# A change to a kernel

A Trainium2 kernel in raw Bass for eight cores. Each change is traced through the code before it is run; then its result is given, and at the end why.

## The kernel

This version passes the check below. Parts that the changes do not touch are left out, as marked.

~~~python
import numpy as np
import ml_dtypes
from contextlib import ExitStack
import concourse.bass as bass
import concourse.mybir as mybir
from concourse.bass_utils import run_bass_kernel_spmd
F32 = mybir.dt.float32
BF16 = mybir.dt.bfloat16
AF = mybir.ActivationFunctionType
ALU = mybir.AluOpType
BFNP = ml_dtypes.bfloat16
D = 1024
S = 4096
NT = 8
NC = 8
H = 16
HD = 64
# ... lines 18 to 20 left out
NJ = 32
EPS = 1e-5
class Kern:
    def __init__(self, nc, stack):
# ... lines 25 to 28 left out
        self.wloads = [0] * 33
        E = stack.enter_context
        self.xT = nc.dram_tensor("xT", [D, S], F32, kind="ExternalInput")
        self.outT = nc.dram_tensor("outT", [D, S], F32, kind="ExternalOutput")
# ... lines 33 to 39 stand in the diff
        di = {}
# ... lines 41 to 47 stand in the diff
        ]:
            di[name] = nc.dram_tensor(name, shape, F32, kind="ExternalInput")
        for name, shape in [("COSR", [128, S]), ("SINR", [128, S]),
                            ("SEL2", [2, 128]), ("TRIM", [128, 128])]:
            di[name] = nc.dram_tensor(name, shape, BF16, kind="ExternalInput")
        self.di = di
        self.xnt = [E(nc.sbuf_tensor(f"xnt{t}", [128, S], BF16)) for t in range(NT)]
# ... lines 55 to 67 stand in the diff
        return self.sems[name]
    def wsem(self, i):
        return self.sem(f"w_loaded{i}")
def feat(dram, c0, width=512):
    return dram[:, c0:c0 + width].rearrange("(t p) s -> p t s", p=128)
def chunked(buf, width=512):
    return buf[:, :].rearrange("p (t s) -> p t s", s=width)
def stage_end(k):
    k.stage += 1
    done = k.sem("stage_done")
    nc = k.nc
    nc.tensor.drain().then_inc(done, 1)
    nc.scalar.drain().then_inc(done, 1)
    nc.vector.drain().then_inc(done, 1)
    nc.gpsimd.drain().then_inc(done, 1)
    nc.sync.drain().then_inc(done, 1)
    nc.tensor.wait_ge(done, 5 * k.stage)
    nc.scalar.wait_ge(done, 5 * k.stage)
    nc.vector.wait_ge(done, 5 * k.stage)
    nc.gpsimd.wait_ge(done, 5 * k.stage)
    nc.sync.wait_ge(done, 5 * k.stage)
def const_sp(k):
    q = k.nc.sync
# ... lines 91 to 104 stand in the diff
    t = k.nc.tensor
    r_mean, r_var, r_rstd = rows
    t.wait_ge(k.sem("ln_cast"), i + 1)
    for f in range(NT):
        t.matmul(pst[0:1, :], k.ones_c16[:, :], xb[:, f * 512:(f + 1) * 512],
                 start=(f == 0), stop=(f == NT - 1))
    t.wait_ge(k.sem("ln_square"), i + 1)
    for f in range(NT):
        ins = t.matmul(pst[32:33, :], k.ones_c16[:, :], xsq[:, f * 512:(f + 1) * 512],
                       start=(f == 0), stop=(f == NT - 1))
    ins.then_inc(k.sem("ln_sums"), 1)
    t.wait_ge(k.sem("ln_rows"), i + 1)
    t.matmul(pbm[:, :], k.ones_rf[:, :], r_mean[:, :], start=True, stop=True)
    t.wait_ge(k.sem("ln_rstd"), i + 1)
    t.matmul(pbr[:, :], k.ones_rf[:, :], r_rstd[:, :],
             start=True, stop=True).then_inc(k.sem("ln_bcast"), 1)
def ln_act(k, i, src, xsq, rows):
    a = k.nc.scalar
    r_mean, r_var, r_rstd = rows
    a.activation(xsq[:, :], src[:, :], AF.Square).then_inc(k.sem("ln_square"), 1)
    a.wait_ge(k.sem("ln_rows"), i + 1)
    a.activation(r_rstd[:, :], r_var[:, :], AF.Ln)
    a.drain()
    a.activation(r_rstd[:, :], r_rstd[:, :], AF.Exp, scale=-0.5).then_inc(k.sem("ln_rstd"), 1)
def ln_dve(k, i, src, xb, pst, pbm, pbr, rows, c0):
    v = k.nc.vector
    r_mean, r_var, r_rstd = rows
    v.drain()
    v.tensor_copy(xb[:, :], src[:, :]).then_inc(k.sem("ln_cast"), 1)
    v.wait_ge(k.sem("ln_sums"), i + 1)
    v.tensor_single_scalar(r_mean[:, :], pst[0:1, :], 1.0 / D, ALU.mult)
    v.tensor_scalar(r_var[:, :], pst[32:33, :], 1.0 / D, EPS, op0=ALU.mult, op1=ALU.add)
    v.drain()
    v.tensor_tensor(r_rstd[:, :], r_mean[:, :], r_mean[:, :], ALU.mult)
    v.drain()
    v.tensor_tensor(r_var[:, :], r_var[:, :], r_rstd[:, :],
                    ALU.subtract).then_inc(k.sem("ln_rows"), 1)
    v.wait_ge(k.sem("ln_bcast"), i + 1)
    for f in range(NT):
        fs = slice(f * 512, (f + 1) * 512)
        v.tensor_tensor(xb[:, fs], src[:, fs], pbm[:, :], ALU.subtract)
    v.drain()
    for f in range(NT):
        ins = v.tensor_tensor(k.xnt[f][:, c0:c0 + 512], xb[:, f * 512:(f + 1) * 512],
                              pbr[:, :], ALU.mult)
    ins.then_inc(k.sem("ln_done"), 1)
def ln0_sp(k, m):
    q = k.nc.sync
    for ch in range(8):
        b = ch % 2
        if ch >= 2:
            q.wait_ge(k.sem("ln_done"), ch - 1)
        q.dma_start(chunked(m["xf"][b]), feat(k.xT, ch * 512)).then_inc(k.sem(f"x_in{b}"), 16)
def ln0_pe(k, m):
    k.nc.tensor.wait_ge(k.sem("ones_set"), 1)
    for ch in range(8):
# ... lines 161 to 163 left out
    for ch in range(8):
# ... lines 165 to 168 left out
    for ch in range(8):
# ... lines 170 to 173 left out
def ln0(k):
    nc = k.nc
    with ExitStack() as p:
        E = p.enter_context
        m = {
            "xf": [E(nc.sbuf_tensor(f"p0_xf{i}", [128, NT * 512], F32)) for i in range(2)],
            "xb": [E(nc.sbuf_tensor(f"p0_xb{i}", [128, NT * 512], BF16)) for i in range(2)],
            "xsq": [E(nc.sbuf_tensor(f"p0_xsq{i}", [128, NT * 512], BF16)) for i in range(2)],
            "rows": [(E(nc.sbuf_tensor(f"p0_rm{i}", [1, 512], F32)),
                      E(nc.sbuf_tensor(f"p0_rv{i}", [1, 512], F32)),
                      E(nc.sbuf_tensor(f"p0_rs{i}", [1, 512], F32))) for i in range(2)],
            "pst": [E(nc.psum_tensor(f"p0_pstats{i}", [33, 512], F32)) for i in range(2)],
            "pbm": [E(nc.psum_tensor(f"p0_pbm{i}", [128, 512], F32)) for i in range(2)],
# ... lines 187 to 193 stand in the diff
        ln0_act(k, m)
        ln0_dve(k, m)
    stage_end(k)
# ... lines 197 to 208 stand in the diff
        for tt in range(NT):
            sl = slice((ch * 8 + tt) * 128, (ch * 8 + tt) * 128 + 128)
            for half in range(2):
                n = (ch * 8 + tt) * 2 + half
                hs = slice(half * 512, half * 512 + 512)
                if n >= 2:
                    t.wait_ge(k.sem("k_acted"), n - 1)
                for kt in range(NT):
                    if n == 0:
                        t.wait_ge(k.wsem(kt), k.wloads[kt])
                    t.matmul(m["ppk"][half][:, :], k.xnt[kt][:, sl], m["wka"][kt][:, hs],
                             start=(kt == 0), stop=False)
                if n == 0:
                    t.wait_ge(k.wsem(16), k.wloads[16])
# ... lines 223 to 226 left out
                for kt in range(NT):
                    if n == 0:
                        t.wait_ge(k.wsem(8 + kt), k.wloads[8 + kt])
                    t.matmul(m["ppv"][half][:, :], k.xnt[kt][:, sl], m["wva"][kt][:, hs],
                             start=(kt == 0), stop=False)
                if n == 0:
                    t.wait_ge(k.wsem(17), k.wloads[17])
# ... lines 234 to 237 left out
        for dt in range(NT):
            for eh in range(2):
# ... lines 240 to 242 left out
                for tt in range(NT):
                    ins = t.matmul(m["pkv"][eh][:, :],
# ... lines 245 to 247 left out
                ins.then_inc(k.sem("pkv_full"), 1)
        for tt in range(NT):
            for eh in range(2):
                ins = t.matmul(m["pks"][eh][:, :], k.ones_c16[:, :],
# ... lines 252 to 260 left out
def kv_dve(k, m):
    v = k.nc.vector
    for ch in range(4):
        if ch > 0:
            v.wait_ge(k.sem("kbuf_used"), ch)
        for tt in range(NT):
            for half in range(2):
                n = (ch * 8 + tt) * 2 + half
                hs = slice(half * 512, half * 512 + 512)
# ... lines 270 to 281 left out
        for dt in range(NT):
            for eh in range(2):
# ... lines 284 to 289 left out
                else:
                    if dt == 0 and eh == 0:
                        v.drain()
                    v.tensor_tensor(m["KV32"][dt][:, es], m["KV32"][dt][:, es],
                                    m["pkv"][eh][:, :], ALU.add).then_inc(k.sem("kv_added"), 1)
    v.wait_ge(k.sem("kbuf_used"), 4)
    v.drain()
    v.tensor_single_scalar(m["r_ks"][:, 0:512], m["pks"][0][:, :], 1e-6, ALU.add)
    v.tensor_single_scalar(m["r_ks"][:, 512:1024], m["pks"][1][:, :], 1e-6, ALU.add)
    v.drain()
# ... lines 300 to 313 left out
def kv(k, m):
    nc = k.nc
    with ExitStack() as pa:
        E = pa.enter_context
# ... lines 318 to 327 left out
        m["ppk"] = [E(nc.psum_tensor(f"ppk{i}", [128, 512], F32)) for i in range(2)]
        m["ppv"] = [E(nc.psum_tensor(f"ppv{i}", [128, 512], F32)) for i in range(2)]
        m["pkv"] = [E(nc.psum_tensor(f"pkv{i}", [128, 512], F32)) for i in range(2)]
        m["pks"] = [E(nc.psum_tensor(f"pks{i}", [1, 512], F32)) for i in range(2)]
        kv_pool(k, m)
        kv_pe(k, m)
        kv_act(k, m)
        kv_dve(k, m)
# ... lines 336 to 341 stand in the diff
    for t in range(NT):
        load_w(k, 8 + t, m["woa"][t][:, :], k.di["WoaT"][t * 128:(t + 1) * 128, :])
def ctx_sp(k, m):
    q = k.nc.sync
    for ch in range(8):
        if ch > 0:
            q.wait_ge(k.sem("x1_summed"), ch)
        q.dma_start(chunked(m["xf"]), feat(k.xT, ch * 512)).then_inc(k.sem("res_in"), 16)
        q.wait_ge(k.sem("x1_summed"), ch + 1)
        q.dma_start(feat(k.scr1, ch * 512), chunked(m["x1f"])).then_inc(k.sem("res_out"), 16)
# ... lines 352 to 357 stand in the diff
            n = ch * NT + ot
            os_ = slice(ot * 128, ot * 128 + 128)
            if n >= 2:
                t.wait_ge(k.sem("q_acted"), n - 1)
            for kt in range(NT):
                if n == 0:
                    t.wait_ge(k.wsem(kt), k.wloads[kt])
                t.matmul(m["ppa"][ot % 2][:, :], m["wqa"][kt][:, os_], k.xnt[kt][:, cols],
# ... lines 366 to 372 stand in the diff
            ins = t.matmul(m["pst"][0:1, :], m["ksumT"][:, dt:dt + 1], m["qch"][dt][:, :],
                           start=(dt == 0), stop=(dt == NT - 1))
        ins.then_inc(k.sem("z_full"), 1)
        for et in range(NT):
# ... lines 377 to 379 left out
            for dt in range(NT):
                ins = t.matmul(m["ppb"][et % 2][:, :],
                               m["KV16"][dt][:, et * 128:et * 128 + 128], m["qch"][dt][:, :],
                               start=(dt == 0), stop=(dt == NT - 1))
# ... lines 384 to 390 stand in the diff
            os_ = slice(ot * 128, ot * 128 + 128)
            if ot >= 2:
                t.wait_ge(k.sem("o_scaled"), n - 1)
            elif ch > 0:
                t.wait_ge(k.sem("ln_done"), 8 + ch)
            for et in range(NT):
                if n == 0:
# ... lines 398 to 407 stand in the diff
        for ot in range(NT):
            n = ch * NT + ot
            a.wait_ge(k.sem("q_min"), n + 1)
# ... lines 411 to 420 stand in the diff
            tm = m["tm"][n % 2]
            v.wait_ge(k.sem("ppa_full"), n + 1)
            v.drain()
            v.tensor_single_scalar(tm[:, :], m["ppa"][ot % 2][:, :], 0.0,
                                   ALU.min).then_inc(k.sem("q_min"), 1)
            v.wait_ge(k.sem("q_exp"), n + 1)
            v.scalar_tensor_tensor(m["qch"][ot][:, :], m["ppa"][ot % 2][:, :], 0.0, tm[:, :],
                                   op0=ALU.max, op1=ALU.add).then_inc(k.sem("q_acted"), 1)
        v.wait_ge(k.sem("z_full"), ch + 1)
        v.tensor_copy(r_z[:, :], m["pst"][0:1, :])
        v.drain()
        v.reciprocal(r_rz[:, :], r_z[:, :])
        v.tensor_copy(m["r_z16"][:, :], r_z[:, :]).then_inc(k.sem("z_recip"), 1)
# ... lines 434 to 438 left out
        v.tensor_copy(m["zbs"][:, :], m["pzb"][:, :])
        if ch > 0:
            v.wait_ge(k.sem("res_out"), 16 * ch)
        v.drain()
        for ot in range(NT):
            osl = slice(ot * 512, ot * 512 + 512)
            v.wait_ge(k.sem("ppt_full"), ch * NT + ot + 1)
            v.tensor_tensor(m["x1f"][:, osl], m["ppt"][ot % 2][:, :], m["zbs"][:, :],
                            ALU.mult).then_inc(k.sem("o_scaled"), 1)
        v.wait_ge(k.sem("res_in"), 16 * (ch + 1))
# ... lines 449 to 455 stand in the diff
    with ExitStack() as pb:
        E = pb.enter_context
        m["wqa"] = [E(nc.sbuf_tensor(f"wqa{t}", [128, D], BF16)) for t in range(NT)]
        m["wqa_b"] = E(nc.sbuf_tensor("wqa_b", [1, D], BF16))
        m["woa"] = [E(nc.sbuf_tensor(f"woa{t}", [128, D], BF16)) for t in range(NT)]
        m["qch"] = [E(nc.sbuf_tensor(f"qch{t}", [128, 512], BF16)) for t in range(NT)]
        m["cch"] = [E(nc.sbuf_tensor(f"cch{t}", [128, 512], BF16)) for t in range(NT)]
        m["xf"] = E(nc.sbuf_tensor("p1_xf", [128, NT * 512], F32))
        m["x1f"] = E(nc.sbuf_tensor("p1_x1f", [128, NT * 512], F32))
        m["xb"] = E(nc.sbuf_tensor("p1_xb", [128, NT * 512], BF16))
# ... lines 466 to 471 stand in the diff
        m["ppt"] = [E(nc.psum_tensor(f"ppt{i}", [128, 512], F32)) for i in range(2)]
        m["pzb"] = E(nc.psum_tensor("pzb", [128, 512], F32))
        m["pst"] = E(nc.psum_tensor("p1_pstats", [33, 512], F32))
# ... lines 475 to 479 left out
    stage_end(k)
def linear_attention(k):
    nc = k.nc
    with ExitStack() as outer:
        E = outer.enter_context
        m = {
            "KV16": [E(nc.sbuf_tensor(f"KV16_{t}", [128, D], BF16)) for t in range(NT)],
            "ksumT": E(nc.sbuf_tensor("ksumT", [128, NT], BF16)),
# ... lines 488 to 637 stand in the diff
    for t in range(NT):
        load_w(k, t, m["wkb"][t][:, :], k.di["Wkb"][t * 128:(t + 1) * 128, :])
        load_w(k, 8 + t, m["wvb"][t][:, :], k.di["Wvb"][t * 128:(t + 1) * 128, :])
    for t in range(NT):
        load_w(k, 16 + t, m["wqp"][t][:, :], k.di["Wqb_perm"][t * 128:(t + 1) * 128, :])
    g.dma_start(m["vdec0"][:, :], k.di["Vdec"][0:128, :]).then_inc(k.sem("dec_in"), 16)
    g.dma_start(m["vdec1"][:, :], k.di["Vdec"][128:192, :]).then_inc(k.sem("dec_in"), 16)
    g.dma_start(m["kp0"][:, :], k.di["KDpos"][0:128, :]).then_inc(k.sem("dec_in"), 16)
    g.dma_start(m["kp1"][:, :], k.di["KDpos"][128:192, :]).then_inc(k.sem("dec_in"), 16)
    g.dma_start(m["kn0"][:, :], k.di["KDneg"][0:128, :]).then_inc(k.sem("dec_in"), 16)
    g.dma_start(m["kn1"][:, :], k.di["KDneg"][128:192, :]).then_inc(k.sem("dec_in"), 16)
def zq_sp(k, m):
    q = k.nc.sync
    q.dma_start(m["cosr"][:, :], k.di["COSR"][:, :]).then_inc(k.sem("rope_in"), 16)
    q.dma_start(m["sinr"][:, :], k.di["SINR"][:, :]).then_inc(k.sem("rope_in"), 16)
    q.wait_ge(k.sem("rope_in"), 32)
def zq_pe(k, m):
    t = k.nc.tensor
    p8 = m["p8"]
    for ch in range(8):
        cols = slice(ch * 512, ch * 512 + 512)
        if ch > 0:
            t.wait_ge(k.sem("q_copied"), ch)
        for kt in range(NT):
            if ch == 0:
                t.wait_ge(k.wsem(kt), k.wloads[kt])
            t.matmul(p8[0][:, :], m["wkb"][kt][:, 0:128], k.xnt[kt][:, cols],
                     start=(kt == 0), stop=(kt == NT - 1))
        for kt in range(NT):
            t.matmul(p8[1][0:64, :], m["wkb"][kt][:, 128:192], k.xnt[kt][:, cols],
                     start=(kt == 0), stop=(kt == NT - 1))
        for kt in range(NT):
            if ch == 0:
                t.wait_ge(k.wsem(8 + kt), k.wloads[8 + kt])
            t.matmul(p8[2][:, :], m["wvb"][kt][:, 0:128], k.xnt[kt][:, cols],
                     start=(kt == 0), stop=(kt == NT - 1))
        for kt in range(NT):
            ins = t.matmul(p8[3][0:64, :], m["wvb"][kt][:, 128:192], k.xnt[kt][:, cols],
                           start=(kt == 0), stop=(kt == NT - 1))
        ins.then_inc(k.sem("z_full_b"), 1)
        t.wait_ge(k.sem("z_copied"), ch + 1)
        for ot in range(NT):
            for kt in range(NT):
                if ch == 0 and ot == 0:
                    t.wait_ge(k.wsem(16 + kt), k.wloads[16 + kt])
                ins = t.matmul(p8[ot][:, :], m["wqp"][kt][:, ot * 128:ot * 128 + 128],
                               k.xnt[kt][:, cols], start=(kt == 0), stop=(kt == NT - 1))
        ins.then_inc(k.sem("q_full"), 1)
def zq_dve(k, m):
    v = k.nc.vector
    p8 = m["p8"]
    for ch in range(8):
        cols = slice(ch * 512, ch * 512 + 512)
# ... lines 691 to 696 left out
        for ot in range(NT):
# ... lines 698 to 702 left out
def zq(k, m):
    nc = k.nc
    with ExitStack() as bb:
        E = bb.enter_context
# ... lines 707 to 711 left out
        m["wvb"] = [E(nc.sbuf_tensor(f"wvb{t}", [128, VR], BF16)) for t in range(NT)]
        m["wqp"] = [E(nc.sbuf_tensor(f"wqp{t}", [128, D], BF16)) for t in range(NT)]
        m["p8"] = [E(nc.psum_tensor(f"p8_{i}", [128, 512], F32)) for i in range(8)]
# ... lines 715 to 728 left out
def attn_pe(k, m):
    t_ = k.nc.tensor
    psc, expb, vpair, kpair = m["psc"], m["expb"], m["vpair"], m["kpair"]
    def values(g):
# ... lines 733 to 736 left out
        c0 = first_col(c, t)
# ... lines 738 to 749 left out
    for p in range(8):
# ... lines 751 to 753 left out
        for ch in range(8):
            cols = slice(ch * 512, ch * 512 + 512)
# ... lines 756 to 776 left out
        for i, (c, t) in enumerate(TILES):
            g = p * NTL + i
            b = g % 2
            c0 = first_col(c, t)
            tsl = slice(t * 128, t * 128 + 128)
            if i >= 2:
                t_.wait_ge(k.sem("e_done"), g - 1)
            t_.matmul(psc[b][:, c0:512], kpair[0:64, tsl],
                      k.xnt[p][0:64, c * 512 + c0:(c + 1) * 512],
                      start=True, stop=True, tile_position=(0, 0))
            t_.matmul(psc[b][:, 512 + c0:1024], kpair[64:128, tsl],
                      k.xnt[p][64:128, c * 512 + c0:(c + 1) * 512],
                      start=True, stop=True, tile_position=(64, 0)).then_inc(k.sem("s_full"), 1)
            if i > 0:
                values(g - 1)
        values(p * NTL + NTL - 1)
# ... lines 793 to 799 stand in the diff
        r = m["rd"][tail % 2]
        a.wait_ge(k.sem("y_added"), p * NTL + 2 * (c + 1) * (c + 2))
        if tail >= 2:
            a.wait_ge(k.sem(f"rd_out{tail % 2}"), 32 * (tail // 2))
        a.activation(ln0[:, :], py0[64:65, :], AF.Ln)
        a.activation(ln1[:, :], py1[64:65, :], AF.Ln)
        a.drain()
        a.activation(r[:, 0:512], ln0[:, :], AF.Exp, scale=-1.0)
        a.activation(r[:, 512:1024], ln1[:, :], AF.Exp,
                     scale=-1.0).then_inc(k.sem("y_recip"), 1)
    for p in range(8):
        for i, (c, t) in enumerate(TILES):
            g = p * NTL + i
            b = g % 2
            c0 = first_col(c, t)
# ... lines 815 to 817 left out
            if not masked(c, t):
                a.activation(expb[b][:, :], psc[b][:, :], AF.Exp,
                             scale=0.125).then_inc(k.sem("e_done"), 1)
            else:
                a.activation(expb[b][:, c0:512], psc[b][:, c0:512], AF.Exp, scale=0.125)
                a.activation(expb[b][:, 512 + c0:1024], psc[b][:, 512 + c0:1024], AF.Exp,
                             scale=0.125).then_inc(k.sem("e_done"), 1)
# ... lines 825 to 832 left out
def attn_dve(k, m):
# ... lines 834 to 836 left out
    def rope_q(p):
        x = k.xnt[p]
        v.drain()
        swap_halves(v, m["qB"], x)
        v.drain()
# ... lines 842 to 858 left out
    for p in range(8):
# ... lines 860 to 863 left out
        for ch in range(8):
            cols = slice(ch * 512, ch * 512 + 512)
# ... lines 866 to 874 left out
        v.tensor_tensor(m["kpair"][:, :], m["kpair"][:, :], m["kB"][:, :],
                        ALU.add).then_inc(k.sem("k_roped"), 1)
# ... lines 877 to 881 left out
        for i, (c, t) in enumerate(TILES):
            g = p * NTL + i
            b = g % 2
            c0 = first_col(c, t)
            if masked(c, t):
# ... lines 887 to 889 left out
                v.tensor_tensor(expb[b][:, 512 + c0:512 + c0 + 128],
                                expb[b][:, 512 + c0:512 + c0 + 128], trim[:, :],
                                ALU.mult).then_inc(k.sem("mask_done"), 1)
# ... lines 893 to 895 left out
def attn_sp(k, m):
    q = k.nc.sync
    q.dma_start(m["trim"][:, :], k.di["TRIM"][:, :]).then_inc(k.sem("trim_in"), 16)
# ... lines 899 to 913 left out
    q.wait_ge(k.sem("rd_out0"), 32 * 32)
    q.wait_ge(k.sem("rd_out1"), 32 * 32)
def attn(k, m):
# ... lines 917 to 922 stand in the diff
        m["qB"] = E(nc.sbuf_tensor("qropeB", [128, S], BF16))
        m["vpair"] = E(nc.sbuf_tensor("vpair", [128, 32 * 130], BF16))
        m["expb"] = [E(nc.sbuf_tensor(f"expb{i}", [128, 1024], BF16)) for i in range(2)]
        m["ybuf"] = [E(nc.sbuf_tensor(f"ybuf{i}", [64, 512], BF16)) for i in range(2)]
        m["rd"] = [E(nc.sbuf_tensor(f"r_d01_{i}", [1, 1024], BF16)) for i in range(2)]
        m["kpair"] = E(nc.sbuf_tensor("kpair", [128, S], BF16))
        m["trim"] = E(nc.sbuf_tensor("trim", [128, 128], BF16))
        m["psc"] = [E(nc.psum_tensor(f"psc{i}", [128, 1024], F32)) for i in range(2)]
        m["pys"] = [[E(nc.psum_tensor(f"py{s_}{h_}", [65, 512], F32)) for h_ in range(2)]
# ... lines 932 to 940 left out
def proj_sp(k, m):
    q = k.nc.sync
    q.dma_start(m["sel2"][:, :], k.di["SEL2"][:, :]).then_inc(k.sem("sel_in"), 16)
    def load_y(ch):
        b = ch % 2
        cols = slice(ch * 512, ch * 512 + 512)
        if ch >= 2:
            q.wait_ge(k.sem("p_full"), NT * (ch - 1))
        q.dma_start(chunked(m["ybT"][b]), feat(k.yscr, ch * 512)).then_inc(k.sem(f"yb_in{b}"), 16)
# ... lines 950 to 953 left out
    for ch in range(8):
# ... lines 955 to 958 left out
        q.dma_start(chunked(m["xf"]), feat(k.scr2, ch * 512)).then_inc(k.sem("p_res_in"), 16)
        q.wait_ge(k.sem("x3_summed"), NT * (ch + 1))
        q.dma_start(feat(k.scr3, ch * 512), chunked(m["x3f"])).then_inc(k.sem("x3_out"), 16)
    q.wait_ge(k.sem("x3_out"), 16 * 8)
def proj_pe(k, m):
# ... lines 964 to 969 left out
        for kt in range(NT):
# ... lines 971 to 976 left out
    bcast(0)
    for ch in range(8):
        if ch + 1 < 8:
# ... lines 980 to 986 stand in the diff
            for kt in range(NT):
                if ch == 0 and ot == 0:
                    t.wait_ge(k.wsem(kt), k.wloads[kt])
                ins = t.matmul(m["pr"][ot % 2][:, :], m["wpr"][kt][:, ot * 128:ot * 128 + 128],
# ... lines 991 to 1001 stand in the diff
        b = ch % 2
        v.wait_ge(k.sem(f"yb_in{b}"), 32 * (ch // 2 + 1))
        for kt in range(NT):
            ks = slice(kt * 512, kt * 512 + 512)
            v.wait_ge(k.sem("bc_full"), ch * NT + kt + 1)
            v.tensor_tensor(m["ybT"][b][:, ks], m["ybT"][b][:, ks], m["pbc"][kt % 2][:, :],
                            ALU.mult).then_inc(k.sem("y_normed"), 1)
    normalise(0)
    for ch in range(8):
# ... lines 1011 to 1014 left out
            v.wait_ge(k.sem("x3_out"), 16 * ch)
        for ot in range(NT):
            osl = slice(ot * 512, ot * 512 + 512)
# ... lines 1018 to 1024 stand in the diff
    with ExitStack() as p3:
# ... lines 1026 to 1031 stand in the diff
            "xf": E(nc.sbuf_tensor("p3_xf", [128, NT * 512], F32)),
            "x3f": E(nc.sbuf_tensor("p3_x3f", [128, NT * 512], F32)),
            "xb": E(nc.sbuf_tensor("p3_xb", [128, NT * 512], BF16)),
            "xsq": E(nc.sbuf_tensor("p3_xsq", [128, NT * 512], BF16)),
            "pr": [E(nc.psum_tensor(f"pr{i}", [128, 512], F32)) for i in range(2)],
            "pb": [E(nc.psum_tensor(f"pb{i}", [128, 512], F32)) for i in range(2)],
            "pbc": [E(nc.psum_tensor(f"pbc{i}", [128, 512], F32)) for i in range(2)],
            "pst": E(nc.psum_tensor("pst3", [33, 512], F32)),
# ... lines 1040 to 1046 left out
def softmax_attention(k):
    nc = k.nc
    with ExitStack() as outer:
        E = outer.enter_context
        m = {
# ... lines 1052 to 1056 left out
            "sinr": E(nc.sbuf_tensor("sinr", [128, S], BF16)),
# ... lines 1058 to 1065 left out
def build_program():
    nc = bass.Bass("TRN2", target_bir_lowering=False)
    with ExitStack() as stack:
# ... lines 1069 to 1079 stand in the diff
    x = g("L0_attn_a_x")
    xT = np.ascontiguousarray(x.transpose(0, 2, 1))
    shared = {}
    shared["WqaT"] = np.ascontiguousarray(
        np.concatenate([g("L0_attn_a_Wq").T, g("L0_attn_a_bq")[None, :]], axis=0))
    shared["WkaT"] = np.ascontiguousarray(
        np.concatenate([g("L0_attn_a_Wk").T, g("L0_attn_a_bk")[None, :]], axis=0))
    shared["WvaT"] = np.ascontiguousarray(
# ... lines 1088 to 1096 stand in the diff
        base = (h // 2) * 128 + (h % 2) * 64
        for j in range(FF):
            perm[base + j] = h * HD + 2 * j
            perm[base + 32 + j] = h * HD + 2 * j + 1
    shared["Wqb_perm"] = np.ascontiguousarray(g("L0_attn_b_Wq")[:, perm])
    shared["Wkb"] = g("L0_attn_b_Wk")
    shared["Wvb"] = g("L0_attn_b_Wv")
    kd = g("L0_attn_b_key_decoder")
    br_, bi_ = kd[..., 0], kd[..., 1]
    KDpos = np.zeros((VR, D), np.float32)
    KDneg = np.zeros((VR, D), np.float32)
# ... lines 1108 to 1121 left out
    half = HD // 2
# ... lines 1123 to 1138 left out
def kernel(**inputs):
    xT, shared = _host_prep(inputs)
# ... lines 1141 to 1145 left out
~~~

## The check

Each version is built for the chip and then run in the instruction-level simulator with its race detector on. The run must end, and the outputs must be finite and agree with the reference within bounds. A version can fail by a data race, a semaphore race, a deadlock, NaN or inf, wrong values, a read of memory that it has not written, or a refusal by the build. The simulator fills memory that was never written with NaN and refuses most reads of bytes that still belong to an earlier tile. The race detector takes semaphore waits and drains, with what follows from them, as order. Queue order serves between TensorE's matmuls and transposes, except in the row-tile case below; on another engine it does not order a compute instruction's write after an earlier compute instruction's read, whatever the distance. It also counts as data races, when nothing orders them, two engines on one PSUM bank and 32-partition quadrant, reads included; two matmuls from different row tiles of one tiling mode into one bank and quadrant; and two Pool instructions in which different Q7 cores both read or both write the same 16 partitions, the cores being counted from each operand's start partition. A wait on an engine's compute instruction covers its earlier compute instructions. Most reads of SBUF or PSUM bytes last written under another tensor's name are refused, padding included.

## Change 1, to the kernel above

~~~diff
--- before.py
+++ after.py
@@ -33,7 +33,8 @@
         self.scr1 = nc.dram_tensor("scr1", [D, S], F32, kind="Internal")
         self.scr2 = nc.dram_tensor("scr2", [D, S], F32, kind="Internal")
         self.scr3 = nc.dram_tensor("scr3", [D, S], F32, kind="Internal")
-        self.scr_h = nc.dram_tensor("scr_h", [4096, S], BF16, kind="Internal")
+        self.w1b = nc.dram_tensor("w1b", [128, 32 * D], BF16, kind="Internal")
+        self.w2b = nc.dram_tensor("w2b", [128, 32 * D], BF16, kind="Internal")
         self.yscr = nc.dram_tensor("yscr", [D, S], BF16, kind="Internal")
         self.drec = nc.dram_tensor("drec", [H, S], BF16, kind="Internal")
         self.d_ksum = nc.dram_tensor("d_ksum", [D], BF16, kind="Internal")
@@ -41,7 +42,7 @@
         for name, shape in [
             ("WqaT", [D + 1, D]), ("WkaT", [D + 1, D]),
             ("WvaT", [D + 1, D]), ("WoaT", [D, D]), ("boa", [1, D]),
-            ("w1", [D, 4096]), ("b1c", [128, NJ]), ("w2", [4096, D]),
+            ("w1p", [128, 32 * D]), ("b1c", [128, NJ]), ("w2p", [128, 32 * D]),
             ("b2c", [128, NT]), ("Wqb_perm", [D, D]), ("Wkb", [D, VR]),
             ("Wvb", [D, VR]), ("KDpos", [VR, D]), ("KDneg", [VR, D]),
             ("Vdec", [VR, D]), ("Wproj", [D, D]),
@@ -55,13 +56,12 @@
         self.ones_r16 = E(nc.sbuf_tensor("ones_r16", [1, 128], BF16))
         self.ones_c16 = E(nc.sbuf_tensor("ones_c16", [128, 1], BF16))
         self.ones_rf = E(nc.sbuf_tensor("ones_rf", [1, 128], F32))
-        self.ones512 = E(nc.sbuf_tensor("ones512", [1, 512], BF16))
         self.b1_s = E(nc.sbuf_tensor("b1_s", [128, NJ], F32))
         self.b2_s = E(nc.sbuf_tensor("b2_s", [128, NT], F32))
-        self.boa16 = E(nc.sbuf_tensor("s_boa16", [1, D], BF16))
-        self.rows = (E(nc.sbuf_tensor("r_mean", [1, 512], F32)),
-                     E(nc.sbuf_tensor("r_var", [1, 512], F32)),
-                     E(nc.sbuf_tensor("r_rstd", [1, 512], F32)))
+        self.mean_w = E(nc.sbuf_tensor("mean_w", [128, 128], BF16))
+    def row_tiles(self, E, tag):
+        return tuple(E(self.nc.sbuf_tensor(f"{tag}_{n}", [1, 512], F32))
+                     for n in ("mean", "var", "rstd"))
     def sem(self, name):
         if name not in self.sems:
             self.sems[name] = self.stack.enter_context(self.nc.semaphore(name))
@@ -91,14 +91,10 @@
     q.dma_start(k.b1_s[:, :], k.di["b1c"][:, :]).then_inc(k.sem("const_in"), 16)
     q.dma_start(k.b2_s[:, :], k.di["b2c"][:, :]).then_inc(k.sem("const_in"), 16)
     q.wait_ge(k.sem("const_in"), 32)
-def const_pool(k):
-    g = k.nc.gpsimd
-    g.dma_start(k.boa16[:, :], k.di["boa"][:, :]).then_inc(k.sem("boa_in"), 16)
-    g.wait_ge(k.sem("boa_in"), 16)
 def const_dve(k):
     v = k.nc.vector
     v.memset(k.ones_r16[:, :], 1.0)
-    v.memset(k.ones512[:, :], 1.0)
+    v.memset(k.mean_w[:, :], 1.0 / D)
     v.memset(k.ones_c16[:, :], 1.0)
     v.memset(k.ones_rf[:, :], 1.0).then_inc(k.sem("ones_set"), 1)
 def ln_pe(k, i, xb, xsq, pst, pbm, pbr, rows):
@@ -187,7 +183,6 @@
             "pbr": [E(nc.psum_tensor(f"p0_pbr{i}", [128, 512], F32)) for i in range(2)],
         }
         const_sp(k)
-        const_pool(k)
         const_dve(k)
         ln0_sp(k, m)
         ln0_pe(k, m)
@@ -197,12 +192,21 @@
 def load_w(k, i, dst, src):
     k.nc.gpsimd.dma_start(dst, src).then_inc(k.wsem(i), 16)
     k.wloads[i] += 16
+def cast_pool(k):
+    g = k.nc.gpsimd
+    for b in range(8):
+        bs = slice(b * 4096, b * 4096 + 4096)
+        g.dma_start(k.w1b[:, bs], k.di["w1p"][:, bs]).then_inc(k.sem("ffw_cast"), 16)
+    for b in range(8):
+        bs = slice(b * 4096, b * 4096 + 4096)
+        g.dma_start(k.w2b[:, bs], k.di["w2p"][:, bs]).then_inc(k.sem("ffw_cast"), 16)
 def kv_pool(k, m):
     for t in range(NT):
         load_w(k, t, m["wka"][t][:, :], k.di["WkaT"][t * 128:(t + 1) * 128, :])
         load_w(k, 8 + t, m["wva"][t][:, :], k.di["WvaT"][t * 128:(t + 1) * 128, :])
     load_w(k, 16, m["wka_b"][:, :], k.di["WkaT"][D:D + 1, :])
     load_w(k, 17, m["wva_b"][:, :], k.di["WvaT"][D:D + 1, :])
+    cast_pool(k)
 def kv_pe(k, m):
     t = k.nc.tensor
     for ch in range(4):
@@ -336,6 +340,8 @@
         kv_sp(k, m)
     stage_end(k)
 def ctx_pool(k, m):
+    k.nc.gpsimd.memset(m["ones512"][:, :], 1.0).then_inc(k.sem("ones512_set"), 1)
+    k.nc.gpsimd.dma_start(m["boa16"][:, :], k.di["boa"][:, :]).then_inc(k.sem("boa_in"), 16)
     for t in range(NT):
         load_w(k, t, m["wqa"][t][:, :], k.di["WqaT"][t * 128:(t + 1) * 128, :])
     load_w(k, 16, m["wqa_b"][:, :], k.di["WqaT"][D:D + 1, :])
@@ -352,6 +358,8 @@
     q.wait_ge(k.sem("res_out"), 16 * 8)
 def ctx_pe(k, m):
     t = k.nc.tensor
+    t.wait_ge(k.sem("ones512_set"), 1)
+    t.wait_ge(k.sem("boa_in"), 16)
     for ch in range(8):
         cols = slice(ch * 512, ch * 512 + 512)
         for ot in range(NT):
@@ -366,7 +374,7 @@
                          start=(kt == 0), stop=False)
             if n == 0:
                 t.wait_ge(k.wsem(16), k.wloads[16])
-            t.matmul(m["ppa"][ot % 2][:, :], m["wqa_b"][:, os_], k.ones512[:, :],
+            t.matmul(m["ppa"][ot % 2][:, :], m["wqa_b"][:, os_], m["ones512"][:, :],
                      start=False, stop=True).then_inc(k.sem("ppa_full"), 1)
         t.wait_ge(k.sem("q_acted"), NT * (ch + 1))
         for dt in range(NT):
@@ -384,7 +392,7 @@
             ins.then_inc(k.sem("ppb_full"), 1)
         t.wait_ge(k.sem("c_copied"), NT * (ch + 1))
         t.wait_ge(k.sem("z_recip"), ch + 1)
-        t.matmul(m["pzb"][:, :], k.ones_rf[:, :], k.rows[1][:, :],
+        t.matmul(m["pzb"][:, :], k.ones_rf[:, :], m["rows"][1][:, :],
                  start=True, stop=True).then_inc(k.sem("zb_full"), 1)
         for ot in range(NT):
             n = ch * NT + ot
@@ -398,10 +406,10 @@
                     t.wait_ge(k.wsem(8 + et), k.wloads[8 + et])
                 t.matmul(m["ppt"][ot % 2][:, :], m["woa"][et][:, os_], m["cch"][et][:, :],
                          start=(et == 0), stop=False)
-            t.matmul(m["ppt"][ot % 2][:, :], k.boa16[:, os_], m["r_z16"][:, :],
+            t.matmul(m["ppt"][ot % 2][:, :], m["boa16"][:, os_], m["r_z16"][:, :],
                      start=False, stop=True).then_inc(k.sem("ppt_full"), 1)
         t.wait_ge(k.sem("o_scaled"), NT * (ch + 1))
-        ln_pe(k, 8 + ch, m["xb"], m["xsq"], m["pst"], m["ppt"][0], m["ppt"][1], k.rows)
+        ln_pe(k, 8 + ch, m["xb"], m["xsq"], m["pst"], m["ppt"][0], m["ppt"][1], m["rows"])
 def ctx_act(k, m):
     a = k.nc.scalar
     for ch in range(8):
@@ -411,10 +419,10 @@
             a.activation(m["tm"][n % 2][:, :], m["tm"][n % 2][:, :],
                          AF.Exp).then_inc(k.sem("q_exp"), 1)
         a.wait_ge(k.sem("x1_summed"), ch + 1)
-        ln_act(k, 8 + ch, m["x1f"], m["xsq"], k.rows)
+        ln_act(k, 8 + ch, m["x1f"], m["xsq"], m["rows"])
 def ctx_dve(k, m):
     v = k.nc.vector
-    r_z, r_rz, _ = k.rows
+    r_z, r_rz, _ = m["rows"]
     for ch in range(8):
         for ot in range(NT):
             n = ch * NT + ot
@@ -449,7 +457,7 @@
         v.drain()
         v.tensor_tensor(m["x1f"][:, :], m["x1f"][:, :], m["xf"][:, :],
                         ALU.add).then_inc(k.sem("x1_summed"), 1)
-        ln_dve(k, 8 + ch, m["x1f"], m["xb"], m["pst"], m["ppt"][0], m["ppt"][1], k.rows,
+        ln_dve(k, 8 + ch, m["x1f"], m["xb"], m["pst"], m["ppt"][0], m["ppt"][1], m["rows"],
                ch * 512)
 def ctx(k, m):
     nc = k.nc
@@ -466,6 +474,9 @@
         m["xsq"] = E(nc.sbuf_tensor("p1_xsq", [128, NT * 512], BF16))
         m["tm"] = [E(nc.sbuf_tensor(f"tm1_{i}", [128, 512], F32)) for i in range(2)]
         m["zbs"] = E(nc.sbuf_tensor("zbs", [128, 512], F32))
+        m["ones512"] = E(nc.sbuf_tensor("ones512", [1, 512], BF16))
+        m["boa16"] = E(nc.sbuf_tensor("s_boa16", [1, D], BF16))
+        m["rows"] = k.row_tiles(E, "p1")
         m["r_z16"] = E(nc.sbuf_tensor("r_z16", [1, 512], BF16))
         m["ppa"] = [E(nc.psum_tensor(f"ppa{i}", [128, 512], F32)) for i in range(2)]
         m["ppb"] = [E(nc.psum_tensor(f"ppb{i}", [128, 512], F32)) for i in range(2)]
@@ -488,150 +499,190 @@
         }
         kv(k, m)
         ctx(k, m)
-def up_pool(k, m):
-    for t in range(NT):
-        load_w(k, t, m["w1s"][t][:, :], k.di["w1"][t * 128:(t + 1) * 128, :])
-def up_pe(k, m, r):
+NB = 4
+HALF = 512
+def ff_sp(k, m, r):
+    q = k.nc.sync
+    if r == 0:
+        q.wait_ge(k.sem("ffw_cast"), 16 * 16)
+    for n in range(64):
+        b = n % 16
+        src = k.w1b if b < 8 else k.w2b
+        if n >= NB:
+            C, o = divmod(n - NB, 16)
+            if o < 8:
+                q.wait_ge(k.sem("pph_full"), ((r * 4 + C) * 8 + o + 1) * 8)
+            else:
+                q.wait_ge(k.sem("py_full"), ((r * 4 + C) * 8 + o - 7) * 2)
+        q.dma_start(m["ring"][n % NB][:, :],
+                    src[:, (b % 8) * 4096:(b % 8) * 4096 + 4096]
+                    ).then_inc(k.sem(f"blk_in{n % NB}"), 16)
+    for i in range(NB):
+        q.wait_ge(k.sem(f"blk_in{i}"), 16 * (r + 1) * 64 // NB)
+def ff_pool(k, m, r, src, dst):
+    g = k.nc.gpsimd
+    for C in range(4):
+        n = r * 4 + C
+        if C > 0:
+            g.wait_ge(k.sem("ff_out"), 16 * n)
+            if r == 0:
+                g.wait_ge(k.sem("fln_done"), 2 * C)
+        g.dma_start(chunked(m["xf"], 1024), feat(src, C * 1024, 1024)).then_inc(k.sem("ff_res_in"), 16)
+        g.wait_ge(k.sem("y_summed"), 16 * (n + 1))
+        g.dma_start(feat(dst, C * 1024, 1024), chunked(m["xf"], 1024)).then_inc(k.sem("ff_out"), 16)
+    g.wait_ge(k.sem("ff_out"), 16 * 4 * (r + 1))
+def ff_pe(k, m, r):
     t = k.nc.tensor
-    for ch in range(8):
-        cols = slice(ch * 512, ch * 512 + 512)
+    pph, pyo, ring, h = m["pph"], m["pyo"], m["ring"], m["h"]
+    def ln_sums(i):
+        c0 = i * HALF
+        t.wait_ge(k.sem("fln_cast"), i + 1)
+        for f in range(NT):
+            t.matmul(m["pmean"][:, :], k.mean_w[:, :], k.xnt[f][:, c0:c0 + HALF],
+                     start=(f == 0), stop=(f == NT - 1))
+        t.wait_ge(k.sem("fln_square"), i + 1)
+        for f in range(NT):
+            ins = t.matmul(m["psq"][:, :], k.mean_w[:, :], m["xsq"][:, f * HALF:(f + 1) * HALF],
+                           start=(f == 0), stop=(f == NT - 1))
+        ins.then_inc(k.sem("fln_sums"), 1)
+    for C in range(4):
         for jt in range(NJ):
-            n = (r * 8 + ch) * NJ + jt
-            if ch * NJ + jt >= 2:
-                t.wait_ge(k.sem("h_acted"), n - 1)
-            for kt in range(NT):
-                if ch == 0 and jt == 0:
-                    t.wait_ge(k.wsem(kt), k.wloads[kt])
-                ins = t.matmul(m["pph"][jt % 2][:, :], m["w1s"][kt][:, jt * 128:jt * 128 + 128],
-                               k.xnt[kt][:, cols], start=(kt == 0), stop=(kt == NT - 1))
-            ins.then_inc(k.sem("pph_full"), 1)
-def up_act(k, m, r):
+            n = r * 64 + C * 16 + jt // 4
+            if jt % 4 == 0:
+                t.wait_ge(k.sem(f"blk_in{n % NB}"), 16 * (n // NB + 1))
+            w = ring[n % NB]
+            for half in range(2):
+                u = ((r * 4 + C) * NJ + jt) * 2 + half
+                c0 = C * 1024 + half * HALF
+                if u >= 3:
+                    t.wait_ge(k.sem("h_acted"), u - 2)
+                for kt in range(NT):
+                    ws = (jt % 4) * D + kt * 128
+                    ins = t.matmul(pph[u % 3][:, :], w[:, ws:ws + 128],
+                                   k.xnt[kt][:, c0:c0 + HALF],
+                                   start=(kt == 0), stop=(kt == NT - 1))
+                ins.then_inc(k.sem("pph_full"), 1)
+            if r == 0 and C > 0 and jt in (7, 15):
+                ln_sums((C - 1) * 2 + jt // 8)
+        t.wait_ge(k.sem("h_acted"), (r * 4 + C + 1) * NJ * 2)
+        for ot in range(NT):
+            n = r * 64 + C * 16 + 8 + ot
+            t.wait_ge(k.sem(f"blk_in{n % NB}"), 16 * (n // NB + 1))
+            w = ring[n % NB]
+            for half in range(2):
+                u = ((r * 4 + C) * NT + ot) * 2 + half
+                if u >= 2:
+                    t.wait_ge(k.sem("y_summed"), u - 1)
+                for jt in range(NJ):
+                    hs = jt * 1024 + half * HALF
+                    ins = t.matmul(pyo[half][:, :], w[:, jt * 128:jt * 128 + 128],
+                                   h[:, hs:hs + HALF], start=(jt == 0), stop=(jt == NJ - 1))
+                ins.then_inc(k.sem("py_full"), 1)
+    if r == 0:
+        ln_sums(6)
+        ln_sums(7)
+def ff_act(k, m, r):
     a = k.nc.scalar
-    for ch in range(8):
+    def ln_square(i):
+        xs = chunked(m["xf"], 1024)[:, :, (i % 2) * HALF:(i % 2) * HALF + HALF]
+        a.wait_ge(k.sem("y_summed"), (i // 2 * NT + NT) * 2)
+        if i > 0:
+            a.wait_ge(k.sem("fln_sums"), i)
+        a.activation(chunked(m["xsq"]), xs, AF.Square).then_inc(k.sem("fln_square"), 1)
+    def ln_rstd(i):
+        a.wait_ge(k.sem("fln_var"), i + 1)
+        a.activation(m["var"][:, :], m["var"][:, :], AF.Ln)
+        a.drain()
+        a.activation(m["rstd"][:, :], m["var"][:, :], AF.Exp,
+                     scale=-0.5).then_inc(k.sem("fln_rstd"), 1)
+    for C in range(4):
         for jt in range(NJ):
-            n = (r * 8 + ch) * NJ + jt
-            b = jt % 2
-            a.wait_ge(k.sem("pph_full"), n + 1)
-            if n >= 2:
-                a.wait_ge(k.sem(f"h_out{b}"), 16 * (n // 2))
-            a.activation(m["hs"][b][:, :], m["pph"][b][:, :], AF.Gelu,
-                         bias=k.b1_s[:, jt:jt + 1]).then_inc(k.sem("h_acted"), 1)
-def up_sp(k, m, r):
-    q = k.nc.sync
-    for ch in range(8):
-        cols = slice(ch * 512, ch * 512 + 512)
-        for jt in range(NJ):
-            n = (r * 8 + ch) * NJ + jt
-            b = jt % 2
-            q.wait_ge(k.sem("h_acted"), n + 1)
-            q.dma_start(k.scr_h[jt * 128:jt * 128 + 128, cols],
-                        m["hs"][b][:, :]).then_inc(k.sem(f"h_out{b}"), 16)
-    q.wait_ge(k.sem("h_out0"), 16 * (r + 1) * 128)
-    q.wait_ge(k.sem("h_out1"), 16 * (r + 1) * 128)
-def ff_up(k, r):
+            if r == 0 and C > 0 and jt == 2:
+                ln_square((C - 1) * 2)
+            if r == 0 and C > 0 and jt == 10:
+                ln_rstd((C - 1) * 2)
+                ln_square((C - 1) * 2 + 1)
+            if r == 0 and C > 0 and jt == 18:
+                ln_rstd((C - 1) * 2 + 1)
+            for half in range(2):
+                u = ((r * 4 + C) * NJ + jt) * 2 + half
+                hs = jt * 1024 + half * HALF
+                a.wait_ge(k.sem("pph_full"), u + 1)
+                a.activation(m["h"][:, hs:hs + HALF], m["pph"][u % 3][:, :], AF.Gelu,
+                             bias=k.b1_s[:, jt:jt + 1]).then_inc(k.sem("h_acted"), 1)
+    if r == 0:
+        for i in (6, 7):
+            ln_square(i)
+            ln_rstd(i)
+def ff_dve(k, m, r):
+    v = k.nc.vector
+    def ln_cast(i):
+        c0 = i * HALF
+        hs = (i % 2) * HALF
+        for f in range(NT):
+            ins = v.tensor_copy(k.xnt[f][:, c0:c0 + HALF],
+                                m["xf"][:, f * 1024 + hs:f * 1024 + hs + HALF])
+        ins.then_inc(k.sem("fln_cast"), 1)
+    def ln_norm(i):
+        c0 = i * HALF
+        hs = (i % 2) * HALF
+        v.wait_ge(k.sem("fln_sums"), i + 1)
+        v.tensor_copy(m["mean"][:, :], m["pmean"][:, :])
+        v.drain()
+        v.tensor_tensor(m["rstd"][:, :], m["mean"][:, :], m["mean"][:, :], ALU.mult)
+        v.drain()
+        v.scalar_tensor_tensor(m["var"][:, :], m["psq"][:, :], EPS, m["rstd"][:, :],
+                               op0=ALU.add, op1=ALU.subtract).then_inc(k.sem("fln_var"), 1)
+        for f in range(NT):
+            v.tensor_tensor(k.xnt[f][:, c0:c0 + HALF],
+                            m["xf"][:, f * 1024 + hs:f * 1024 + hs + HALF], m["mean"][:, :],
+                            ALU.subtract)
+        v.wait_ge(k.sem("fln_rstd"), i + 1)
+        v.drain()
+        for f in range(NT):
+            ins = v.tensor_tensor(k.xnt[f][:, c0:c0 + HALF], k.xnt[f][:, c0:c0 + HALF],
+                                  m["rstd"][:, :], ALU.mult)
+        ins.then_inc(k.sem("fln_done"), 1)
+    for C in range(4):
+        for ot in range(NT):
+            for half in range(2):
+                u = ((r * 4 + C) * NT + ot) * 2 + half
+                xs = slice(ot * 1024 + half * HALF, ot * 1024 + half * HALF + HALF)
+                if ot == 0 and half == 0:
+                    v.wait_ge(k.sem("ff_res_in"), 16 * (r * 4 + C + 1))
+                v.wait_ge(k.sem("py_full"), u + 1)
+                v.scalar_tensor_tensor(m["xf"][:, xs], m["pyo"][half][:, :],
+                                       k.b2_s[:, ot:ot + 1], m["xf"][:, xs], op0=ALU.add,
+                                       op1=ALU.add).then_inc(k.sem("y_summed"), 1)
+        if r == 0:
+            v.drain()
+            ln_cast(C * 2)
+            ln_cast(C * 2 + 1)
+            ln_norm(C * 2)
+            ln_norm(C * 2 + 1)
+def ff(k, r, src, dst):
     nc = k.nc
     with ExitStack() as p:
         E = p.enter_context
         m = {
-            "w1s": [E(nc.sbuf_tensor(f"f{r}w1_{t}", [128, 4096], BF16)) for t in range(NT)],
-            "hs": [E(nc.sbuf_tensor(f"f{r}hs{i}", [128, 512], BF16)) for i in range(2)],
-            "pph": [E(nc.psum_tensor(f"f{r}pph{i}", [128, 512], F32)) for i in range(2)],
+            "ring": [E(nc.sbuf_tensor(f"f{r}ring{i}", [128, 4096], BF16)) for i in range(NB)],
+            "h": E(nc.sbuf_tensor(f"f{r}h", [128, NJ * 1024], BF16)),
+            "xf": E(nc.sbuf_tensor(f"f{r}xf", [128, NT * 1024], F32)),
+            "pph": [E(nc.psum_tensor(f"f{r}pph{i}", [128, 512], F32)) for i in range(3)],
+            "pyo": [E(nc.psum_tensor(f"f{r}pyo{i}", [128, 512], F32)) for i in range(2)],
         }
-        up_pool(k, m)
-        up_pe(k, m, r)
-        up_act(k, m, r)
-        up_sp(k, m, r)
-    stage_end(k)
-OTS = (3, 4, 5, 6, 7, 0, 1, 2)
-def down_pool(k, m):
-    for j in range(NJ):
-        load_w(k, j, m["w2s"][j][:, :], k.di["w2"][j * 128:(j + 1) * 128, :])
-def down_sp(k, m, r, src, dst):
-    q = k.nc.sync
-    for ch in range(8):
-        cols = slice(ch * 512, ch * 512 + 512)
-        n = r * 8 + ch
-        for g in range(8):
-            G = n * 8 + g
-            if ch * 8 + g >= 4:
-                q.wait_ge(k.sem("hb_used"), G - 3)
-            q.dma_start(chunked(m["hb"][g % 4]),
-                        k.scr_h[g * 512:(g + 1) * 512, cols].rearrange("(t p) s -> p t s", p=128)
-                        ).then_inc(k.sem(f"hb_in{g % 4}"), 16)
-            if g == 0:
-                if ch > 0:
-                    q.wait_ge(k.sem("y_summed"), n)
-                q.dma_start(chunked(m["xf"]), feat(src, ch * 512)).then_inc(k.sem("ff_res_in"), 16)
-            if g == 3 and ch > 0:
-                q.wait_ge(k.sem("y_summed"), n)
-                q.dma_start(feat(dst, (ch - 1) * 512),
-                            chunked(m["x2f"])).then_inc(k.sem("ff_out"), 16)
-    q.wait_ge(k.sem("y_summed"), r * 8 + 8)
-    q.dma_start(feat(dst, 7 * 512), chunked(m["x2f"])).then_inc(k.sem("ff_out"), 16)
-    q.wait_ge(k.sem("ff_out"), 16 * 8 * (r + 1))
-def down_pe(k, m, r):
-    t = k.nc.tensor
-    for ch in range(8):
-        n = r * 8 + ch
-        for g in range(8):
-            G = n * 8 + g
-            t.wait_ge(k.sem(f"hb_in{g % 4}"), 16 * (G // 4 + 1))
-            for ot in OTS:
-                if g == 0 and ch > 0:
-                    if r == 0 and ot < 3:
-                        t.wait_ge(k.sem("ln_done"), 16 + ch)
-                    else:
-                        t.wait_ge(k.sem("y_summed"), n)
-                for jj in range(4):
-                    jt = g * 4 + jj
-                    if ch == 0 and ot == OTS[0]:
-                        t.wait_ge(k.wsem(jt), k.wloads[jt])
-                    ins = t.matmul(m["pyo"][ot][:, :], m["w2s"][jt][:, ot * 128:ot * 128 + 128],
-                                   m["hb"][g % 4][:, jj * 512:jj * 512 + 512],
-                                   start=(jt == 0), stop=(jt == NJ - 1))
-            ins.then_inc(k.sem("hb_used"), 1)
         if r == 0:
-            ln_pe(k, 16 + ch, m["xb"], m["xsq"], m["pyo"][0], m["pyo"][1], m["pyo"][2], k.rows)
-def down_act(k, m, r):
-    if r == 0:
-        for ch in range(8):
-            k.nc.scalar.wait_ge(k.sem("y_summed"), ch + 1)
-            ln_act(k, 16 + ch, m["x2f"], m["xsq"], k.rows)
-def down_dve(k, m, r):
-    v = k.nc.vector
-    for ch in range(8):
-        n = r * 8 + ch
-        v.wait_ge(k.sem("hb_used"), 8 * (n + 1))
-        v.wait_ge(k.sem("ff_res_in"), 16 * (n + 1))
-        if n > 0:
-            v.wait_ge(k.sem("ff_out"), 16 * n)
-        for ot in range(NT):
-            osl = slice(ot * 512, ot * 512 + 512)
-            ins = v.scalar_tensor_tensor(m["x2f"][:, osl], m["pyo"][ot][:, :],
-                                         k.b2_s[:, ot:ot + 1], m["xf"][:, osl],
-                                         op0=ALU.add, op1=ALU.add)
-        ins.then_inc(k.sem("y_summed"), 1)
-        if r == 0:
-            ln_dve(k, 16 + ch, m["x2f"], m["xb"], m["pyo"][0], m["pyo"][1], m["pyo"][2],
-                   k.rows, ch * 512)
-def ff_down(k, r, src, dst):
-    nc = k.nc
-    with ExitStack() as p:
-        E = p.enter_context
-        m = {
-            "w2s": [E(nc.sbuf_tensor(f"f{r}w2_{j}", [128, D], BF16)) for j in range(NJ)],
-            "hb": [E(nc.sbuf_tensor(f"f{r}hb{i}", [128, 4 * 512], BF16)) for i in range(4)],
-            "xf": E(nc.sbuf_tensor(f"f{r}xf", [128, NT * 512], F32)),
-            "x2f": E(nc.sbuf_tensor(f"f{r}x2f", [128, NT * 512], F32)),
-            "xb": E(nc.sbuf_tensor(f"f{r}xb", [128, NT * 512], BF16)),
-            "xsq": E(nc.sbuf_tensor(f"f{r}xsq", [128, NT * 512], BF16)),
-            "pyo": [E(nc.psum_tensor(f"f{r}pyo{o}", [128, 512], F32)) for o in range(NT)],
-        }
-        down_pool(k, m)
-        down_sp(k, m, r, src, dst)
-        down_pe(k, m, r)
-        down_act(k, m, r)
-        down_dve(k, m, r)
+            m["xsq"] = E(nc.sbuf_tensor("fxsq", [128, NT * HALF], BF16))
+            m["mean"] = E(nc.sbuf_tensor("fmean", [128, HALF], F32))
+            m["var"] = E(nc.sbuf_tensor("fvar", [128, HALF], F32))
+            m["rstd"] = E(nc.sbuf_tensor("frstd", [128, HALF], F32))
+            m["pmean"] = E(nc.psum_tensor("fpmean", [128, 512], F32))
+            m["psq"] = E(nc.psum_tensor("fpsq", [128, 512], F32))
+        ff_sp(k, m, r)
+        ff_pool(k, m, r, src, dst)
+        ff_pe(k, m, r)
+        ff_act(k, m, r)
+        ff_dve(k, m, r)
     stage_end(k)
 def zq_pool(k, m):
     g = k.nc.gpsimd
@@ -793,7 +844,7 @@
 def attn_act(k, m):
     a = k.nc.scalar
     psc, expb = m["psc"], m["expb"]
-    ln0, ln1 = k.rows[1], k.rows[2]
+    ln0, ln1 = m["rows"][1], m["rows"][2]
     def recip(tail):
         p, c = divmod(tail, 8)
         py0, py1 = m["pys"][tail % 2]
@@ -917,6 +968,7 @@
     nc = k.nc
     with ExitStack() as rp:
         E = rp.enter_context
+        m["rows"] = k.row_tiles(E, "at")
         m["kpre"] = E(nc.sbuf_tensor("kpre", [128, S], BF16))
         m["kB"] = E(nc.sbuf_tensor("kB", [128, S], BF16))
         m["qA"] = E(nc.sbuf_tensor("qropeA", [128, S], BF16))
@@ -980,7 +1032,7 @@
             bcast(ch + 1)
         t.wait_ge(k.sem("y_normed"), NT * (ch + 1))
         if ch > 0:
-            t.wait_ge(k.sem("ln_done"), 24 + ch)
+            t.wait_ge(k.sem("ln_done"), 16 + ch)
         for ot in range(NT):
             if ot >= 2:
                 t.wait_ge(k.sem("x3_summed"), ch * NT + ot - 1)
@@ -991,11 +1043,11 @@
                                m["ybT"][ch % 2][:, kt * 512:kt * 512 + 512],
                                start=(kt == 0), stop=(kt == NT - 1))
             ins.then_inc(k.sem("p_full"), 1)
-        ln_pe(k, 24 + ch, m["xb"], m["xsq"], m["pst"], m["pb"][0], m["pb"][1], k.rows)
+        ln_pe(k, 16 + ch, m["xb"], m["xsq"], m["pst"], m["pb"][0], m["pb"][1], m["rows"])
 def proj_act(k, m):
     for ch in range(8):
         k.nc.scalar.wait_ge(k.sem("x3_summed"), NT * (ch + 1))
-        ln_act(k, 24 + ch, m["x3f"], m["xsq"], k.rows)
+        ln_act(k, 16 + ch, m["x3f"], m["xsq"], m["rows"])
 def proj_dve(k, m):
     v = k.nc.vector
     def normalise(ch):
@@ -1018,7 +1070,7 @@
             v.wait_ge(k.sem("p_full"), ch * NT + ot + 1)
             v.tensor_tensor(m["x3f"][:, osl], m["pr"][ot % 2][:, :], m["xf"][:, osl],
                             ALU.add).then_inc(k.sem("x3_summed"), 1)
-        ln_dve(k, 24 + ch, m["x3f"], m["xb"], m["pst"], m["pb"][0], m["pb"][1], k.rows,
+        ln_dve(k, 16 + ch, m["x3f"], m["xb"], m["pst"], m["pb"][0], m["pb"][1], m["rows"],
                ch * 512)
 def proj(k):
     nc = k.nc
@@ -1026,6 +1078,7 @@
         E = p3.enter_context
         m = {
             "wpr": [E(nc.sbuf_tensor(f"wpr{t}", [128, D], BF16)) for t in range(NT)],
+            "rows": k.row_tiles(E, "p3"),
             "sel2": E(nc.sbuf_tensor("sel2", [2, 128], BF16)),
             "drecb": [E(nc.sbuf_tensor(f"drecb{i}", [2, 8 * 512], BF16)) for i in range(2)],
             "ybT": [E(nc.sbuf_tensor(f"ybT{i}", [128, 8 * 512], BF16)) for i in range(2)],
@@ -1069,11 +1122,9 @@
         k = Kern(nc, stack)
         ln0(k)
         linear_attention(k)
-        ff_up(k, 0)
-        ff_down(k, 0, k.scr1, k.scr2)
+        ff(k, 0, k.scr1, k.scr2)
         softmax_attention(k)
-        ff_up(k, 1)
-        ff_down(k, 1, k.scr3, k.outT)
+        ff(k, 1, k.scr3, k.outT)
     return nc
 def _host_prep(inputs):
     g = lambda n: np.ascontiguousarray(np.asarray(inputs[n], dtype=np.float32))
@@ -1088,9 +1139,11 @@
         np.concatenate([g("L0_attn_a_Wv").T, g("L0_attn_a_bv")[None, :]], axis=0))
     shared["WoaT"] = np.ascontiguousarray(g("L0_attn_a_Wo").T)
     shared["boa"] = np.ascontiguousarray(g("L0_attn_a_bo")[None, :])
-    shared["w1"] = g("L0_ffn_w1")
+    w1 = g("L0_ffn_w1").reshape(NT, 128, NJ, 128)
+    shared["w1p"] = np.ascontiguousarray(w1.transpose(1, 2, 0, 3)).reshape(128, 32 * D)
     shared["b1c"] = np.ascontiguousarray(g("L0_ffn_b1").reshape(NJ, 128).T)
-    shared["w2"] = g("L0_ffn_w2")
+    w2 = g("L0_ffn_w2").reshape(NJ, 128, NT, 128)
+    shared["w2p"] = np.ascontiguousarray(w2.transpose(1, 2, 0, 3)).reshape(128, 32 * D)
     shared["b2c"] = np.ascontiguousarray(g("L0_ffn_b2").reshape(NT, 128).T)
     perm = np.zeros(D, dtype=np.int64)
     for h in range(H):
~~~

### Trace

1. The hunks, in order.
 - Kern DRAM: `scr_h` goes; `w1b`, `w2b` [128, 32768] BF16 come. Inputs `w1`, `w2` become `w1p`, `w2p`.
 - Kern SBUF: `ones512`, `boa16` and `rows` leave; `mean_w` [128,128] and the `row_tiles` helper come.
 - Constants: `const_pool` and its call go; `mean_w` is set to 1/D.
 - kv: `cast_pool` issues 16 casting DMAs on `ffw_cast`.
 - ctx: Pool sets `ones512` and loads `boa16`; PE waits for both; `m["rows"]` replaces `k.rows`.
 - FFN: up and down stages become one `ff`, with a weight ring, resident `h`, `xf`, 3+2 PSUM tiles, and for r=0 `pmean`, `psq` and interleaved layer norm on the `fln_*` semaphores.
 - attn and proj: own `rows`; `ln_done` and the LN index move from 24 to 16.
 - Host: w1 and w2 are repacked.

2. Space in `ff` r=0, in bytes per partition. `xnt` takes 8·8192 = 65536, ring 4·8192 = 32768, `h` 65536, `xf` 32768, `xsq` 8192, mean/var/rstd 3·2048 = 6144. The sum is 210944. Constants are 256+2+512+128+32+256 = 1186, so 212130. The Trainium skill's SBUF page gives about 208 KiB usable. About 700 bytes remain, which covers small padding of six constants. PSUM takes 3+2+2 = 7 banks of 8. Both fit, the SBUF narrowly.

3. Are the moved constants written before their reads? `ones512` is set by Pool with `ones512_set`, and PE does `t.wait_ge(k.sem("ones512_set"), 1)`. `boa16` arrives on `boa_in` and PE waits for 16. `mean_w` is set before the `ones_set` increment on the last memset, which `ln0_pe` waits for. The p1 row r_z is copied by DVE before `z_recip`. Those close.

4. `ln_done` numbering: ln0 gives 8, ctx gives 8, and the FFN now uses `fln_done`. Proj therefore starts at 16, and `16 + ch` is the count needed at chunk ch.

5. Casts: eight blocks of 4096 columns each for `w1b` and `w2b`, 16 DMAs of 16 = 256. SP waits `16 * 16` before its first read. All increments are needed for the full sum, so no partial count can pass. Casting is issued from gpsimd, where it is allowed.

6. Packing. `w1p` reshaped [p, jt, kt, 128]: column jt·1024 + kt·128. PE uses `ws = (jt % 4) * D + kt * 128` within block jt//4, and 4·1024 = 4096 per block. `w2p` is [p, ot, jt, 128], where j is the contraction row; block ot has 4096 columns and PE reads `jt * 128`. Both agree.

7. Ring. Block n=4 waits for block 0: C=0, o=0, `pph_full` ≥ 8, which is 4 jt of 2 halves. Block n=12 waits for block 8: `py_full` ≥ (0+8-7)·2 = 2, ot 0 with two halves. For n=63, block 59 gives C=3, o=11: (24+4)·2 = 56 against units for ot=3 ending at 3·16+8 = 56. With r=1 the PE index starts at 64, 64//4+1 = 17, and each slot received 16 loads in r=0. Each refill follows a PE count that comes after PE's wait on the slot, so the semaphore is not shared by two loads in flight.

8. PSUM tiles. `pph[u % 3]` at u=3 waits `h_acted` ≥ 1, unit 0 evacuated; u=255 waits 253, unit 252, the same slot. `pyo[half]` at u=2 waits `y_summed` ≥ 1. ACT overwrites `h` for the next C only after `pph_full` of that C, which PE issues after all earlier down matmuls. These close.

9. `xf`. Pool's load for C=1 waits `ff_out` ≥ 16 and `fln_done` ≥ 2. The latter follows DVE's subtractions, and ACT's squares through `fln_square` and `fln_sums`. DVE waits `ff_res_in` ≥ 32 before adding. `ff_out` has one DMA in flight at a time.

10. Does the interleaving deadlock? For C=1: ACT squares half 0 at jt=2, PE sums at jt=7, DVE gives `fln_var`, ACT takes it at jt=10 and squares half 1, PE sums at jt=15, ACT at jt=18. PE reaches jt=15 using `h_acted` that ACT issues after jt=10. No step needs a later one.

11. DVE scratch. In `ln_norm(i+1)` the copy into `mean` follows the subtractions that read it, with `v.drain()` between. The write of `rstd` follows the drain after the copy, so also the multiplications that read it. `var` is rewritten after `fln_rstd`. `xsq` is rewritten after `fln_sums` ≥ i. `scalar_tensor_tensor` takes one PSUM tensor, `psq`, and SBUF `rstd`, which is legal on VectorE.

12. Is the single `pmean` bank protected between PE's sums i+1 and DVE's read for i? PE's first wait is `t.wait_ge(k.sem("fln_cast"), i + 1)`, then it writes `pmean` at once; `fln_square` is waited for only before `psq`. DVE issues `ln_cast(C * 2)` and `ln_cast(C * 2 + 1)` before `ln_norm(C * 2)`, so within such a pair the cast count says nothing about the `pmean` read of `ln_norm(C * 2)`.
 Middle trip, i=0 to 1: PE at jt=15 of C=1 has waited on `h_acted` for units of about jt=14, which ACT issues after `ln_rstd(0)` waited `fln_var` ≥ 1. That follows `tensor_copy(mean, pmean)` on DVE. Ordered. i=1 to 2: PE at jt=7 of C=2 follows ACT's jt=18 of C=1, which waited `fln_var` ≥ 2. Ordered too.

13. The tail: `ln_sums(6)` then `ln_sums(7)`, with no up matmuls and no `h_acted` wait between. DVE: cast 6 makes `fln_cast` 7, cast 7 makes it 8, then `ln_norm(6)` waits `fln_sums` ≥ 7. PE: `ln_sums(6)` ends with the increment to 7. `ln_sums(7)` waits `fln_cast` ≥ 8, which DVE gave before `ln_norm(6)`, and starts eight matmuls into `pmean`. DVE passes `fln_sums` ≥ 7 on the same increment and runs `v.tensor_copy(m["mean"][:, :], m["pmean"][:, :])`. Nothing orders the PE write after that read: the next PE wait, `fln_square` ≥ 8, comes after the `pmean` matmuls. The `psq` side is safe, because ACT's `ln_square(7)` follows `ln_rstd(6)`. The Trainium skill's PSUM page says a TensorE write beside a VectorE read in one bank and quadrant is a collision with wrong data.

14. Weighing. Build limits, weight packing, ring, semaphores and the in-loop layer norm close. The unordered access of step 13 exists on every schedule of the first FFN's tail: PE writes `pmean` for half 7 while DVE reads half 6. It would also spoil a mean, but the race is met first. The forecast is a data race on PSUM.

Verdict before the run: it fails with a data race (chance of passing: 4 in 100).

### Result

The version failed with a data race.

~~~text
PsumBankConflict: PSUM bank conflict (core 0): DVE READ(fpmean) and the earlier PE WRITE(fpmean) both use PSUM bank 5, partitions 0-31, and nothing orders them: the earlier instruction is PE instruction #7963 and engine DVE is only synchronized with PE instructions through #7960.
Prior Instruction I-11272 :  PE Matmult out=[dt.float32@fpmean_set:[[512, 128], [1, 512]]] in=[dt.bfloat16@xnt2_set+3584:[[4096, 128], [1, 512]], dt.bfloat16@mean_w_set:[[128, 128], [1, 128]]] start_tensor_calc=False stop_tensor_calc=False tile_size=(128, 128) tile_position=(0, 0) 
Current Instruction I-12199 : DVE TensorCopy out=[dt.float32@fmean_set:[[512, 128], [1, 512]]] in=[dt.float32@fpmean_set:[[512, 128], [1, 512]]] 
~~~

## Trying a fix

Step 13 found this fault. PE #7963 is the f=2 matmul of `ln_sums(7)`: `xnt2` at offset 3584 = 7·512, writing `fpmean`. DVE's `TensorCopy` is `ln_norm(6)`'s, ordered only through #7960. PE needs `fln_var` ≥ i before its first `pmean` matmul.

~~~diff
--- before.py
+++ after.py
@@ -537,4 +537,6 @@
     def ln_sums(i):
         c0 = i * HALF
+        if i > 0:
+            t.wait_ge(k.sem("fln_var"), i)
         t.wait_ge(k.sem("fln_cast"), i + 1)
         for f in range(NT):
~~~

The increment of `fln_var` to i follows DVE's reads of `pmean` and `psq` for i-1, so both banks are free. Its needs, `fln_sums` ≥ i included, come from earlier PE work, so no cycle arises: `ln_norm(6)` can give 7 before `ln_sums(7)` starts. Space is unchanged and the increments are all DVE's, in order. The remaining risk is a second fault in the late stages, which the stopped run did not reach; the printed counts there close. Chance of passing: 89 in 100.

The patched version passed the check.

The pass confirms that the added `fln_var` wait orders the reported pair, that it deadlocks nothing, and that the stages the first run never reached hold too; the patched version was not run on a chip. It cures the fault. In the loop `h_acted` already carried that order, so the wait binds only in the tail, where `pmean` sums of half 7 may no longer start beside the half 6 copy. No other printed place needs mending.

## Why change 1 failed

The deciding rule is the check's: two engines on one PSUM bank and quadrant need an order, reads included. Before the change `ln_dve` gave each chunk's `ln_cast` only after the previous chunk's layer norm had read its statistics, so PE's wait on the cast covered the bank as well. Issuing both casts ahead of `ln_norm` took that away.

The results on a chip could be wrong too: the Trainium skill's PSUM page says that a TensorE write and a VectorE read at once in one bank and quadrant raise `PSUM_COLLISION`, and that the colliding reader mostly gets wrong data.

The trace in hindsight. The forecast was right, by the true cause. Step 13 decided it: the next PE wait, on `fln_square`, "comes after the `pmean` matmuls". Recounted: 3+2 tiles before it put `fpmean` in bank 5, as printed. Step 12 holds for the in-loop pairs, where `h_acted` carries `fln_var`: at jt=15 PE has seen the unit of jt=14 half 0, later than ACT's `ln_rstd` at jt=10. The pass of the patched version, with only the wait added, settles the checks of ring (step 7) and deadlock (step 10) in the simulator.

To carry over. When a PSUM accumulator is reused by iterations whose separation comes only from unrelated work between them, check the tail where that work is missing: the wait before the next matmul must follow the previous evacuation, not merely the next input's readiness.
